# A change to a kernel

A Trainium2 kernel in raw Bass. Each change is traced through the code before it is run; then its result is given, and at the end why.

## The inputs

From the reference program:

~~~python
kernel_name = 'mk_xattn_ffn_d1_seqx_r4_92d52c'
~~~

The reference program's inputs, by name, type and shape:

~~~text
x: float32 [16, 256, 512]
ctx_2048: float32 [16, 256, 512]
L0_ffn_W1: float32 [2048, 512]
L0_ffn_W2: float32 [512, 2048]
~~~

## The kernel

This version passes the check below. Parts that the changes do not touch are left out, as marked.

~~~python
import concourse.bass as bass
from concourse import mybir
from contextlib import ExitStack
B, S, D = 16, 256, 512
HEADS = 8
DH = S // HEADS
F = 2048
P = 128
TILES = B * S // P
TH = P // DH
NC = D // P
UNITS = NC * TH
FC = F // D
FG = F // P
RING = 4
STACK = 16 * 3
EPS = 1e-5
# ... lines 18 to 23 stand in the diff
    def __init__(self, i, b, looped):
        self.i, self.b, self.looped = i, b, looped
    def has(self, off):
        return self.looped or 0 <= RING * self.i + self.b + off < TILES
    def at(self, per_tile, off, more):
        return self.i * (RING * per_tile) + (per_tile * (self.b + off) + more)
    def lap(self, off, each):
        return self.i * each + each * ((self.b + off) // RING + 1)
    def ring(self, off):
        return (self.b + off) % RING
def wait(engine, sem, slot, per_tile, off, more):
    value = slot.at(per_tile, off, more)
    if slot.looped or value > 0:
        engine.wait_ge(sem, value)
def wait_alone(engine, sem, slot, per_tile, off, more, passed):
    wait(engine, sem, slot, per_tile, off, more)
    if slot.looped:
        engine.sem_inc(passed, 1)
def build(nc, x, ctx_in, w1, w2, out):
    f32 = mybir.dt.float32
    f16 = mybir.dt.float16
    ALU = mybir.AluOpType
    ACT = mybir.ActivationFunctionType
    AX = mybir.AxisListType
# ... lines 48 to 51 left out
    w1_v = w1.rearrange("(g p) d -> p g d", p=P)
    w2_v = w2.rearrange("(g p) f -> p g f", p=P)
    stack = ExitStack()
    with stack:
        def sb(name, shape, dt):
            return stack.enter_context(nc.sbuf_tensor(name, shape, dt))
        def pb(name, shape, dt):
            return stack.enter_context(nc.psum_tensor(name, shape, dt))
        def sem(name):
            return stack.enter_context(nc.semaphore(name))
        xs = sb("xs", [P, RING, D], f32)
        xr = sb("xr", [P, 2, D], f32)
        cs = sb("cs", [P, RING, D], f32)
        xn = sb("xn", [P, 2, D], f32)
        qh = sb("qh", [P, 2, D], f16)
        ql = sb("ql", [P, 2, D], f16)
        kh = sb("kh", [P, 2, D], f16)
        kl = sb("kl", [P, 2, D], f16)
# ... lines 70 to 89 stand in the diff
        cparts = sb("cparts", [P, RING, 2, UNITS], f16)
        crow = sb("crow", [2 * UNITS, 2, P], f16)
        bn1 = sb("bn1", [P, RING, 6], f32)
        mv1 = sb("mv1", [P, RING, 2], f32)
        sm1 = sb("sm1", [P, RING, 8], f32)
        bn2 = sb("bn2", [P, RING, 6], f32)
        mv2 = sb("mv2", [P, RING, 2], f32)
        sm2 = sb("sm2", [P, RING, 8], f32)
        hmx = sb("hmx", [P, RING, FC], f32)
        sm3 = sb("sm3", [P, RING, 8], f32)
        wst = sb("wst", [P, 2, 12], f32)
        half = sb("half", [P, 1], f32)
        ones = sb("ones", [P, DH], f32)
        idf = sb("idf", [P, P], f32)
        idh = sb("idh", [P, P], f16)
        NEGMU, VEPS, RSTD, GABS, GALL, GC, INVG, ESC = range(8)
        AM, AMC, RQ, SQ, HZ = range(3, 8)
        HMAX, HS, HR, QS, FO = range(5)
        st = [pb(f"st{k}", [P, D], f32) for k in range(2)]
        mxp = [pb(f"mxp{k}", [P, D], f32) for k in range(2)]
        pv = pb("pv", [P, D], f32)
        dn = pb("dn", [P, D], f32)
        bank_a = pb("bank_a", [P, D], f32)
        bank_b = pb("bank_b", [P, D], f32)
        x_loaded = [sem(f"x_loaded{r}") for r in range(RING)]
        c_loaded = [sem(f"c_loaded{r}") for r in range(RING)]
        xr_loaded = [sem(f"xr_loaded{r}") for r in range(2)]
        k_stacked = [sem(f"k_stacked{r}") for r in range(RING)]
        q_stacked = [sem(f"q_stacked{r}") for r in range(RING)]
        c_stacked = [sem(f"c_stacked{r}") for r in range(RING)]
        y_stored = [sem(f"y_stored{r}") for r in range(2)]
        consts = sem("consts")
        consts0 = sem("consts0")
        passed = sem("passed")
        ln1 = sem("ln1")
        LN1 = 9
        ln1p = sem("ln1p")
        kh_done = sem("kh_done")
        qh_done = sem("qh_done")
        mx_done = sem("mx_done")
        max_done = sem("max_done")
        cpart_done = sem("cpart_done")
        ct_done = sem("ct_done")
        ct_evac = sem("ct_evac")
        vt_done = sem("vt_done")
        vt_evac = sem("vt_evac")
        st_done = sem("st_done")
# ... lines 137 to 144 stand in the diff
        f1_done = sem("f1_done")
        tanh_done = sem("tanh_done")
        gate_done = sem("gate_done")
        hmax = sem("hmax")
        HM = 9
        hq_done = sem("hq_done")
        ht_done = sem("ht_done")
        ht_evac = sem("ht_evac")
        f2_done = sem("f2_done")
        y_done = sem("y_done")
        w_loaded = [sem(f"w_loaded{k}") for k in range(2)]
# ... lines 156 to 163 left out
        def _(sp):
# ... lines 165 to 170 left out
            def run(slot, loads=True):
                if slot.has(2):
# ... lines 173 to 177 left out
                    wait(sp, ln1p, slot, 4, 2, 4)
                    for g, part in enumerate((qh, qh, ql)):
                        sp.dma_start(qs[DH * g:DH * (g + 1), r, :, :], part[:, k, :]).then_inc(q_stacked[r], 16)
                if slot.has(3) and loads:
                    load(slot, 3)
                if slot.has(0):
                    k = slot.ring(0) % 2
                    wait_alone(sp, ln2p, slot, 4, -2, 1, passed)
                    sp.dma_start(xr[:, k, :], x_t[slot.at(1, 0, 0), :, :]).then_inc(xr_loaded[k], 16)
                if slot.has(1):
                    r, k = slot.ring(1), slot.ring(1) % 2
                    wait(sp, ct_evac, slot, 1, 1, 1)
                    sp.dma_start(qs[3 * DH:3 * DH + 2, r, :, :].rearrange("o h m -> o (h m)"), crow[:, k, :]).then_inc(c_stacked[r], 16)
                if slot.has(-2):
                    wait_alone(sp, y_done, slot, 1, -2, 1, passed)
                    sp.dma_start(o_t[slot.at(1, -2, 0), :, :], ys[:, slot.ring(-2) % 2, :]).then_inc(y_stored[slot.ring(-2) % 2], 16)
            for r in range(2):
                sp.sem_inc(y_stored[r], 16)
# ... lines 196 to 206 stand in the diff
            with sp.Fori(0, LOOPS) as i:
                for b in range(2, 2 + RING):
                    run(Slot(i, b, True))
            for s in range(2 + LOOPS * RING, TILES + 2):
# ... lines 211 to 216 stand in the diff
            pool.memset(idh[:, :], 0.0).then_inc(consts0, 1)
            pool.memset(ones[:, :], 1.0).then_inc(consts, 1)
            pool.memset(half[:, :], -0.5).then_inc(consts, 1)
            pool.wait_ge(consts0, 2)
            for m in (idf, idh):
                pool.affine_select(out=m[:, :], in_=m[:, :], compare_op=ALU.not_equal, fill=1.0,
                                   base=0, pattern=[[-1, P]], channel_multiplier=1).then_inc(consts, 1)
# ... lines 224 to 267 stand in the diff
                pool.wait_ge(w_step, WS * k + 1)
                pool.partition_all_reduce(wst[:, k, 5:6], wst[:, k, 4:5], P, REDUCE_ADD).then_inc(w_sum, 1)
# ... lines 270 to 277 left out
        def _(act):
            def exp(slot, u):
                c, h = divmod(u, TH)
# ... lines 281 to 340 stand in the diff
                act.wait_ge(w_loaded[k], 16)
                for q in range(4):
                    if q + 4 * k:
                        act.wait_ge(w_abs, q + 4 * k)
                    act.activation(hu[:, :], wraw[:, q * F:(q + 1) * F], ACT.Abs,
                                   accum_out=wst[:, k, q:q + 1]).then_inc(w_abs, 1)
                for g in range(16):
                    bank = (bank_a, bank_b)[g % 2]
                    act.wait_ge(w_t, 16 * k + g + 1)
                    dst = w1t[:, :, g * P:(g + 1) * P] if k == 0 else w2t[:, g, :].rearrange("p (c t) -> p c t", t=P)
                    act.activation(dst, bank[:, :].rearrange("p (c t) -> p c t", t=P), ACT.Copy, bias=-MAGIC).then_inc(w_evac, 1)
# ... lines 352 to 355 left out
                    run(Slot(i, b, True))
            for s in range(30, TILES + 2):
# ... lines 358 to 445 stand in the diff
                sm = sm3[:, r, :]
                hz = sm2[:, r, HZ:HZ + 1]
                wait(dve, hmax, slot, HM, off, 4)
                dve.tensor_reduce(out=sm[:, HMAX:HMAX + 1], in_=hmx[:, r, :], axis=AX.X, op=ALU.max).then_inc(hmax, 1)
                wait(dve, hmax, slot, HM, off, 5)
                dve.tensor_scalar(sm[:, HS:HS + 1], sm[:, HMAX:HMAX + 1], hz, 1e-5, ALU.mult, ALU.max).then_inc(hmax, 1)
                wait(dve, hmax, slot, HM, off, 6)
                dve.reciprocal(sm[:, HR:HR + 1], sm[:, HS:HS + 1]).then_inc(hmax, 1)
# ... lines 454 to 493 stand in the diff
                n = [WS * k]
                def step(ins):
                    n[0] += 1
                    ins.then_inc(w_step, 1)
                dve.wait_ge(w_abs, 4 * (k + 1))
                w = wst[:, k, :]
                step(dve.tensor_reduce(out=w[:, 4:5], in_=w[:, 0:4], axis=AX.X, op=ALU.add))
                dve.wait_ge(w_sum, k + 1)
                step(dve.tensor_scalar(w[:, 6:7], w[:, 5:6], 1.0 / (F * D), 1e-5, ALU.mult, ALU.max))
                dve.wait_ge(w_step, n[0])
# ... lines 504 to 512 stand in the diff
            with dve.Fori(0, 7) as i:
                for b in range(2, 2 + RING):
# ... lines 515 to 518 left out
        def _(pe):
            pe.wait_ge(consts, 5)
            def scores(slot, u):
                c, h = divmod(u, TH)
                r = slot.ring(0)
                if u == 0:
                    pe.wait_ge(c_stacked[r], slot.lap(0, 16))
# ... lines 526 to 631 stand in the diff
                pe.wait_ge(w_step, WS * k + 6)
                for g in range(16):
                    n = 16 * k + g
                    bank = (bank_a, bank_b)[g % 2]
# ... lines 636 to 643 stand in the diff
            run(Slot(0, 1, False))
            with pe.Fori(0, 7) as i:
# ... lines 646 to 649 left out
def kernel(x, ctx_2048, L0_ffn_W1, L0_ffn_W2):
# ... lines 651 to 655 left out
    for name, a in (("x", x), ("ctx", ctx_2048), ("w1", L0_ffn_W1), ("w2", L0_ffn_W2)):
        arrays[name] = np.ascontiguousarray(a)
        args.append(nc.dram_tensor(name, a.shape, mybir.dt.from_np(arrays[name].dtype), kind="ExternalInput").ap())
    args.append(nc.dram_tensor("out", x.shape, mybir.dt.float32, kind="ExternalOutput").ap())
    build(nc, *args)
    return run_bass_kernel_spmd(nc, [arrays], core_ids=[0]).results[0]["out"]
~~~

## The check

Each version is built for the chip and then run in the instruction-level simulator with its race detector on. The run must end, and the outputs must be finite and agree with the reference within bounds. A version can fail by a data race, a semaphore race, a deadlock, NaN or inf, wrong values, a read of memory that it has not written, or a refusal by the build. The simulator fills memory that was never written with NaN and refuses most reads of bytes that still belong to an earlier tile. The race detector takes semaphore waits and drains, with what follows from them, as order. Queue order serves between TensorE's matmuls and transposes, except in the row-tile case below; on another engine it does not order a compute instruction's write after an earlier compute instruction's read, whatever the distance. It also counts as data races, when nothing orders them, two engines on one PSUM bank and 32-partition quadrant, reads included; two matmuls from different row tiles of one tiling mode into one bank and quadrant; and two Pool instructions in which different Q7 cores both read or both write the same 16 partitions, the cores being counted from each operand's start partition. A wait on an engine's compute instruction covers its earlier compute instructions. Most reads of SBUF or PSUM bytes last written under another tensor's name are refused, padding included.

## Change 1, to the kernel above

~~~diff
--- before.py
+++ after.py
@@ -18,6 +18,19 @@
 MAGIC = 12582912.0
 LEVELS = 127.0
 SCALE = DH ** -0.5
+PLAN = dict(
+    prepare=[-31], all_reduce=[-31], rstd=[-30], xn=[-30], key_scale=[-29], kh=[-28], qh=[-28], kl=[-27], ql=[-27],
+    maxima=list(range(-22, -6)),
+    vt=[-8], vt_evac=[-8], cparts=[-6], ct=[-5], ct_evac=[-5],
+    values=[5, 9, 13, 17], sums=[5, 6, 7, 8, 13, 14, 15, 16], denominators=[11, 19],
+    pv_evac=[18], invert=[20], attend=[21], residual=[22], norm2=[23], norm2b=[24], rstd2=[24], xn2=[24],
+    scale2=[26], quantise=[27], xqt=[28], xqt_evac=[28],
+    first=[29, 30, 31, 32], tanh=[29, 30, 31, 32], gate=[30, 31, 32, 33], hidden_max=[30, 31, 32, 33],
+    hidden_scale=[34], hidden_quantise=[35, 36, 37, 38], ht=[36, 37, 38, 39], ht_evac=[36, 37, 38, 39],
+    second=[37, 38, 39, 40], finish=[41],
+)
+def due(u, step):
+    return [(-(at // UNITS), n) for n, at in enumerate(PLAN[step]) if at % UNITS == u]
 REDUCE_MAX = bass.bass_isa.ReduceOp.max
 REDUCE_ADD = bass.bass_isa.ReduceOp.add
 class Slot:
@@ -70,20 +83,21 @@
         ks = sb("ks", [P, RING, TH, D], f16)
         qs = sb("qs", [P, RING, TH, D], f16)
         vt = sb("vt", [P, 2, NC, P], f32)
-        probs = sb("probs", [P, 2, TH, D], f32)
+        probs = sb("probs", [P, NC, TH, D], f32)
         pvs = sb("pvs", [P, 2, D], f32)
-        dns = sb("dns", [P, 2, D], f32)
+        dspread = sb("dspread", [P, D // DH, DH], f32)
+        rspread = sb("rspread", [P, D // DH], f32)
         rden = sb("rden", [P, D], f32)
         att = sb("att", [P, 2, D], f32)
         x1 = sb("x1", [P, RING, D], f32)
         xn2 = sb("xn2", [P, D], f32)
-        xqm = sb("xqm", [P, D], f32)
+        xqm = sb("xqm", [P, 2, D], f32)
         xqt = sb("xqt", [P, NC, P], f16)
         th = sb("th", [P, 2, D], f32)
         hu = sb("hu", [P, F], f32)
         hqt = sb("hqt", [P, FG, P], f16)
         ys = sb("ys", [P, 2, D], f32)
-        wraw = sb("wraw", [P, F * D // P], f32)
+        wraw = probs[:, :, :, :].rearrange("p c h m -> p (c h m)")
         w1t = sb("w1t", [P, NC, F], f16)
         w2t = sb("w2t", [P, FG, D], f16)
         mx = sb("mx", [P, RING, UNITS], f32)
@@ -137,8 +151,10 @@
         exp_done = sem("exp_done")
         pv_done = sem("pv_done")
         pv_evac = sem("pv_evac")
+        sum_done = sem("sum_done")
+        dn_done = sem("dn_done")
         ln2 = sem("ln2")
-        LN2 = 14
+        LN2 = 13
         ln2p = sem("ln2p")
         xqt_done = sem("xqt_done")
         xqt_evac = sem("xqt_evac")
@@ -196,11 +212,11 @@
             first = Slot(0, -3, False)
             load(first, 3)
             load(first, 4)
-            sp.dma_start(wraw[:, :].rearrange("p (g d) -> p g d", d=D), w1_v).then_inc(w_loaded[0], 16)
+            sp.dma_start(wraw.rearrange("p (g d) -> p g d", d=D), w1_v).then_inc(w_loaded[0], 16)
             run(Slot(0, -2, False), loads=False)
             run(Slot(0, -1, False))
             sp.wait_ge(w_t, 16)
-            sp.dma_start(wraw[:, :].rearrange("p (g f) -> p g f", f=F), w2_v).then_inc(w_loaded[1], 16)
+            sp.dma_start(wraw.rearrange("p (g f) -> p g f", f=F), w2_v).then_inc(w_loaded[1], 16)
             run(Slot(0, 0, False))
             run(Slot(0, 1, False))
             LOOPS = 6
@@ -211,6 +227,22 @@
                 run(Slot(LOOPS, s - LOOPS * RING, False))
             for r in range(2):
                 sp.wait_ge(y_stored[r], 16 * (TILES // 2 + 1))
+        def uses(*steps):
+            return sorted((PLAN[step][n], sem, per_tile, m) for step, n, sem, per_tile, m in steps)
+        BANK_A = uses(*[("ht", g, ht_evac, FC, g + 1) for g in range(FC)], ("vt", 0, vt_evac, 1, 1),
+                      ("ct", 0, ct_evac, 1, 1), ("xqt", 0, xqt_evac, 1, 1),
+                      ("first", 1, gate_done, FC, 2), ("first", 3, gate_done, FC, 4))
+        BANK_B = uses(("first", 0, gate_done, FC, 1), ("first", 2, gate_done, FC, 3), ("second", 0, y_done, 1, 1))
+        def bank_free(engine, users, slot, off, at):
+            before = []
+            for place, done, per_tile, m in users:
+                laps = (at - place - 1) // UNITS
+                before.append((place + UNITS * laps, laps, done, per_tile, m))
+            for back in range(3):
+                for place, laps, done, per_tile, m in sorted(before, key=lambda x: -x[0]):
+                    if slot.has(off + laps - back):
+                        wait(engine, done, slot, per_tile, off + laps - back, m)
+                        return
         @block.gpsimd
         def _(pool):
             pool.memset(idf[:, :], 0.0).then_inc(consts0, 1)
@@ -224,44 +256,74 @@
             pool.wait_ge(consts, 4)
             pool.memset(ks[3 * DH:P, :, :, :], -1.0).then_inc(consts, 1)
             pool.wait_ge(consts, 5)
+            def all_reduce(slot, off):
+                sm = sm1[:, slot.ring(off), :]
+                wait_alone(pool, ln1, slot, LN1, off, 2, passed)
+                pool.partition_all_reduce(sm[:, GALL:GALL + 1], sm[:, GABS:GABS + 1], P, REDUCE_MAX).then_inc(ln1p, 1)
+            def rstd(slot, off):
+                sm = sm1[:, slot.ring(off), :]
+                wait_alone(pool, ln1, slot, LN1, off, 5, passed)
+                pool.tensor_tensor(sm[:, RSTD:RSTD + 1], sm[:, VEPS:VEPS + 1], half[:, :], ALU.pow).then_inc(ln1p, 1)
+            def normalise(slot, off):
+                r, k = slot.ring(off), slot.ring(off) % 2
+                sm = sm1[:, r, :]
+                wait_alone(pool, ln1p, slot, 4, off, 2, passed)
+                wait_alone(pool, qh_done, slot, 1, off - 2, 1, passed)
+                pool.tensor_scalar(xn[:, k, :], xs[:, r, :], sm[:, NEGMU:NEGMU + 1], sm[:, RSTD:RSTD + 1],
+                                   ALU.add, ALU.mult).then_inc(ln1p, 1)
+            def query_low(slot, off):
+                k = slot.ring(off) % 2
+                wait_alone(pool, qh_done, slot, 1, off, 1, passed)
+                if slot.has(off - 2):
+                    pool.wait_ge(q_stacked[slot.ring(off - 2)], slot.lap(off - 2, STACK))
+                pool.tensor_tensor(ql[:, k, :], xn[:, k, :], qh[:, k, :], ALU.subtract).then_inc(ln1p, 1)
+            def pair_sum(slot, off, n):
+                pair, h = divmod(n, TH)
+                if h == 0:
+                    wait_alone(pool, pv_done, slot, NC, off, 2 * pair + 1, passed)
+                wait(pool, exp_done, slot, UNITS, off, TH * (2 * pair + 1) + h + 1)
+                pool.tensor_tensor(probs[:, 2 * pair, h, :], probs[:, 2 * pair, h, :], probs[:, 2 * pair + 1, h, :],
+                                   ALU.add).then_inc(sum_done, 1)
+            def residual(slot, off):
+                r = slot.ring(off)
+                wait_alone(pool, ln2, slot, LN2, off, 4, passed)
+                pool.wait_ge(xr_loaded[r % 2], slot.i * 32 + 16 * ((slot.b + off) // 2 + 1))
+                pool.tensor_tensor(x1[:, r, :], att[:, r % 2, :], xr[:, r % 2, :], ALU.add).then_inc(ln2p, 1)
+            def rstd2(slot, off):
+                sm = sm2[:, slot.ring(off), :]
+                wait(pool, ln2, slot, LN2, off, 8)
+                pool.tensor_tensor(sm[:, RSTD:RSTD + 1], sm[:, VEPS:VEPS + 1], half[:, :], ALU.pow).then_inc(ln2p, 1)
+            def normalise2(slot, off):
+                r = slot.ring(off)
+                sm = sm2[:, r, :]
+                wait_alone(pool, ln2p, slot, 4, off, 2, passed)
+                pool.tensor_scalar(xn2[:, :], x1[:, r, :], sm[:, NEGMU:NEGMU + 1], sm[:, RSTD:RSTD + 1],
+                                   ALU.add, ALU.mult).then_inc(ln2p, 1)
+            def quantise(slot, off):
+                r = slot.ring(off)
+                wait_alone(pool, ln2, slot, LN2, off, 12, passed)
+                pool.tensor_scalar(xqm[:, r % 2, :], xn2[:, :], sm2[:, r, SQ:SQ + 1], MAGIC, ALU.mult, ALU.add).then_inc(ln2p, 1)
+            def hidden_quantise(slot, off, g):
+                if g == 0:
+                    wait_alone(pool, hmax, slot, HM, off, 8, passed)
+                pool.tensor_scalar(hu[:, g * D:(g + 1) * D], hu[:, g * D:(g + 1) * D], sm3[:, slot.ring(off), QS:QS + 1], MAGIC,
+                                   ALU.mult, ALU.add).then_inc(hq_done, 1)
             def run(slot):
-                if slot.has(2):
-                    r, k = slot.ring(2), slot.ring(2) % 2
-                    sm = sm1[:, r, :]
-                    wait_alone(pool, ln1, slot, LN1, 2, 2, passed)
-                    pool.partition_all_reduce(sm[:, GALL:GALL + 1], sm[:, GABS:GABS + 1], P, REDUCE_MAX).then_inc(ln1p, 1)
-                    wait(pool, ln1, slot, LN1, 2, 5)
-                    pool.tensor_tensor(sm[:, RSTD:RSTD + 1], sm[:, VEPS:VEPS + 1], half[:, :], ALU.pow).then_inc(ln1p, 1)
-                    wait(pool, ln1p, slot, 4, 2, 2)
-                    wait_alone(pool, qh_done, slot, 1, 0, 1, passed)
-                    pool.tensor_scalar(xn[:, k, :], xs[:, r, :], sm[:, NEGMU:NEGMU + 1], sm[:, RSTD:RSTD + 1],
-                                       ALU.add, ALU.mult).then_inc(ln1p, 1)
-                if slot.has(-2):
-                    r = slot.ring(-2)
-                    wait_alone(pool, hmax, slot, HM, -2, 8, passed)
-                    for g in range(FC):
-                        pool.tensor_scalar(hu[:, g * D:(g + 1) * D], hu[:, g * D:(g + 1) * D], sm3[:, r, QS:QS + 1], MAGIC,
-                                           ALU.mult, ALU.add).then_inc(hq_done, 1)
-                if slot.has(2):
-                    r, k = slot.ring(2), slot.ring(2) % 2
-                    wait(pool, qh_done, slot, 1, 2, 1)
-                    if slot.looped or slot.has(0):
-                        pool.wait_ge(q_stacked[slot.ring(0)], slot.lap(0, STACK))
-                    pool.tensor_tensor(ql[:, k, :], xn[:, k, :], qh[:, k, :], ALU.subtract).then_inc(ln1p, 1)
-                if slot.has(-1):
-                    r = slot.ring(-1)
-                    sm = sm2[:, r, :]
-                    wait(pool, ln2, slot, LN2, -1, 5)
-                    pool.wait_ge(xr_loaded[r % 2], slot.i * 32 + 16 * ((slot.b - 1) // 2 + 1))
-                    pool.tensor_tensor(x1[:, r, :], att[:, r % 2, :], xr[:, r % 2, :], ALU.add).then_inc(ln2p, 1)
-                    wait(pool, ln2, slot, LN2, -1, 9)
-                    pool.tensor_tensor(sm[:, RSTD:RSTD + 1], sm[:, VEPS:VEPS + 1], half[:, :], ALU.pow).then_inc(ln2p, 1)
-                    wait_alone(pool, ln2p, slot, 4, -1, 2, passed)
-                    pool.tensor_scalar(xn2[:, :], x1[:, r, :], sm[:, NEGMU:NEGMU + 1], sm[:, RSTD:RSTD + 1],
-                                       ALU.add, ALU.mult).then_inc(ln2p, 1)
-                    wait(pool, ln2, slot, LN2, -1, 13)
-                    wait_alone(pool, xqt_done, slot, 1, -2, 1, passed)
-                    pool.tensor_scalar(xqm[:, :], xn2[:, :], sm[:, SQ:SQ + 1], MAGIC, ALU.mult, ALU.add).then_inc(ln2p, 1)
+                def each(step, do, numbered=False):
+                    for off, n in due(u, step):
+                        if slot.has(off):
+                            do(slot, off, n) if numbered else do(slot, off)
+                for u in range(UNITS):
+                    each("residual", residual)
+                    each("rstd2", rstd2)
+                    each("xn2", normalise2)
+                    each("quantise", quantise)
+                    each("hidden_quantise", hidden_quantise, True)
+                    each("all_reduce", all_reduce)
+                    each("rstd", rstd)
+                    each("xn", normalise)
+                    each("ql", query_low)
+                    each("sums", pair_sum, True)
             run(Slot(0, -2, False))
             run(Slot(0, -1, False))
             for k in range(2):
@@ -281,60 +343,66 @@
                 r = slot.ring(0)
                 if u == 0:
                     wait(act, ln1, slot, LN1, 0, 8)
-                if h == 0:
-                    wait(act, pv_done, slot, NC, 0, c - 1)
+                if u % (2 * TH) == 0:
+                    wait(act, dn_done, slot, 2, -1, c // 2 + 1)
                 wait(act, st_done, slot, UNITS, 0, u + 1)
-                act.activation(probs[:, c % 2, h, :], st[u % 2][:, :], ACT.Exp, scale=sm1[:, r, ESC:ESC + 1]).then_inc(exp_done, 1)
+                act.activation(probs[:, c, h, :], st[u % 2][:, :], ACT.Exp, scale=sm1[:, r, ESC:ESC + 1]).then_inc(exp_done, 1)
+            def values_evac(slot, off):
+                wait(act, pv_done, slot, NC, off, NC)
+                act.copy(pvs[:, slot.ring(off) % 2, :], pv[:, :]).then_inc(pv_evac, 1)
+            def key_high(slot, off):
+                r, k = slot.ring(off), slot.ring(off) % 2
+                if slot.has(off - 2):
+                    act.wait_ge(k_stacked[slot.ring(off - 2)], slot.lap(off - 2, STACK))
+                wait(act, ln1, slot, LN1, off, 7)
+                act.activation(kh[:, k, :], cs[:, r, :], ACT.Copy, scale=sm1[:, r, INVG:INVG + 1]).then_inc(kh_done, 1)
+            def query_high(slot, off):
+                k = slot.ring(off) % 2
+                if slot.has(off - 2):
+                    act.wait_ge(q_stacked[slot.ring(off - 2)], slot.lap(off - 2, STACK))
+                wait(act, ln1p, slot, 4, off, 3)
+                act.copy(qh[:, k, :], xn[:, k, :]).then_inc(qh_done, 1)
+            def hidden_evac(slot, off, g):
+                wait(act, ht_done, slot, FC, off, g + 1)
+                act.activation(hqt[:, NC * g:NC * (g + 1), :], bank_a[:, :].rearrange("p (c t) -> p c t", t=P),
+                               ACT.Copy, bias=-MAGIC).then_inc(ht_evac, 1)
+            def values_t_evac(slot, off):
+                wait(act, vt_done, slot, 1, off, 1)
+                wait(act, pv_done, slot, NC, off - 2, NC)
+                act.copy(vt[:, slot.ring(off) % 2, :, :], bank_a[:, :].rearrange("p (c t) -> p c t", t=P)).then_inc(vt_evac, 1)
+            def maxima_evac(slot, off):
+                wait(act, ct_done, slot, 1, off, 1)
+                if slot.has(off - 2):
+                    act.wait_ge(c_stacked[slot.ring(off - 2)], slot.lap(off - 2, 16))
+                act.copy(crow[:, slot.ring(off) % 2, :], bank_a[0:2 * UNITS, 0:P // 2].bitcast(f16)).then_inc(ct_evac, 1)
+            def tokens_evac(slot, off):
+                wait(act, xqt_done, slot, 1, off, 1)
+                act.activation(xqt[:, :, :], bank_a[:, :].rearrange("p (c t) -> p c t", t=P),
+                               ACT.Copy, bias=-MAGIC).then_inc(xqt_evac, 1)
+            def tanh(slot, off, fc):
+                bank = (bank_b, bank_a)[fc % 2]
+                wait(act, f1_done, slot, FC, off, fc + 1)
+                wait(act, gate_done, slot, FC, off, fc - 1)
+                if fc == 0:
+                    wait(act, ln2, slot, LN2, off, 13)
+                act.activation(th[:, fc % 2, :], bank[:, :], ACT.Tanh,
+                               scale=sm2[:, slot.ring(off), HZ:HZ + 1]).then_inc(tanh_done, 1)
             def run(slot):
+                def each(step, do, numbered=False):
+                    for off, n in due(u, step):
+                        if slot.has(off):
+                            do(slot, off, n) if numbered else do(slot, off)
                 for u in range(UNITS):
                     if slot.has(0):
                         exp(slot, u)
-                    if slot.has(-1) and u == 2:
-                        k = slot.ring(-1) % 2
-                        wait(act, pv_done, slot, NC, -1, NC)
-                        act.copy(pvs[:, k, :], pv[:, :]).then_inc(pv_evac, 1)
-                        act.copy(dns[:, k, :], dn[:, :]).then_inc(pv_evac, 1)
-                    if slot.has(2) and u == 3:
-                        r, k = slot.ring(2), slot.ring(2) % 2
-                        if slot.has(0):
-                            act.wait_ge(k_stacked[slot.ring(0)], slot.lap(0, STACK))
-                        wait(act, ln1, slot, LN1, 2, 7)
-                        act.activation(kh[:, k, :], cs[:, r, :], ACT.Copy, scale=sm1[:, r, INVG:INVG + 1]).then_inc(kh_done, 1)
-                    if slot.has(2) and u == 4:
-                        k = slot.ring(2) % 2
-                        if slot.has(0):
-                            act.wait_ge(q_stacked[slot.ring(0)], slot.lap(0, STACK))
-                        wait(act, ln1p, slot, 4, 2, 3)
-                        act.copy(qh[:, k, :], xn[:, k, :]).then_inc(qh_done, 1)
-                    if slot.has(-2) and 3 <= u < 3 + FC:
-                        g = u - 3
-                        wait(act, ht_done, slot, FC, -2, g + 1)
-                        act.activation(hqt[:, NC * g:NC * (g + 1), :], bank_a[:, :].rearrange("p (c t) -> p c t", t=P),
-                                       ACT.Copy, bias=-MAGIC).then_inc(ht_evac, 1)
-                    if slot.has(1) and u == 7:
-                        k = slot.ring(1) % 2
-                        wait(act, vt_done, slot, 1, 1, 1)
-                        wait(act, pv_done, slot, NC, -1, NC)
-                        act.copy(vt[:, k, :, :], bank_a[:, :].rearrange("p (c t) -> p c t", t=P)).then_inc(vt_evac, 1)
-                    if slot.has(1) and u == 9:
-                        k = slot.ring(1) % 2
-                        wait(act, ct_done, slot, 1, 1, 1)
-                        if slot.has(-1):
-                            act.wait_ge(c_stacked[slot.ring(-1)], slot.lap(-1, 16))
-                        act.copy(crow[:, k, :], bank_a[0:2 * UNITS, 0:P // 2].bitcast(f16)).then_inc(ct_evac, 1)
-                    if slot.has(-1) and u == 10:
-                        wait(act, xqt_done, slot, 1, -1, 1)
-                        act.activation(xqt[:, :, :], bank_a[:, :].rearrange("p (c t) -> p c t", t=P),
-                                       ACT.Copy, bias=-MAGIC).then_inc(xqt_evac, 1)
-                    if slot.has(-1) and 11 <= u < 11 + FC:
-                        fc = u - 11
-                        bank = (bank_b, bank_a)[fc % 2]
-                        wait(act, f1_done, slot, FC, -1, fc + 1)
-                        wait(act, gate_done, slot, FC, -1, fc - 1)
-                        if fc == 0:
-                            wait(act, ln2, slot, LN2, -1, 14)
-                        act.activation(th[:, fc % 2, :], bank[:, :], ACT.Tanh,
-                                       scale=sm2[:, slot.ring(-1), HZ:HZ + 1]).then_inc(tanh_done, 1)
+                    each("pv_evac", values_evac)
+                    each("ct_evac", maxima_evac)
+                    each("kh", key_high)
+                    each("qh", query_high)
+                    each("ht_evac", hidden_evac, True)
+                    each("vt_evac", values_t_evac)
+                    each("xqt_evac", tokens_evac)
+                    each("tanh", tanh, True)
             run(Slot(0, -2, False))
             run(Slot(0, -1, False))
             for k in range(2):
@@ -358,88 +426,87 @@
                 run(Slot(7, s - 28, False))
         @block.vector
         def _(dve):
-            def prepare(slot):
-                r = slot.ring(2)
+            def prepare(slot, off):
+                r = slot.ring(off)
                 sm = sm1[:, r, :]
-                dve.wait_ge(x_loaded[r], slot.lap(2, 16))
+                dve.wait_ge(c_loaded[r], slot.lap(off, 16))
+                dve.wait_ge(x_loaded[r], slot.lap(off, 16))
                 dve.bn_stats(bn1[:, r, :], xs[:, r, :]).then_inc(ln1, 1)
-                dve.wait_ge(c_loaded[r], slot.lap(2, 16))
                 dve.tensor_reduce(out=sm[:, GABS:GABS + 1], in_=cs[:, r, :], axis=AX.X, op=ALU.max,
                                   apply_absolute_value=True).then_inc(ln1, 1)
-                wait_alone(dve, ln1, slot, LN1, 2, 1, passed)
+                wait_alone(dve, ln1, slot, LN1, off, 1, passed)
                 dve.bn_aggr(mv1[:, r, :], bn1[:, r, :]).then_inc(ln1, 1)
-                wait(dve, ln1, slot, LN1, 2, 3)
+                wait(dve, ln1, slot, LN1, off, 3)
                 dve.tensor_scalar(sm[:, NEGMU:NEGMU + 1], mv1[:, r, 0:1], -1.0, None, ALU.mult).then_inc(ln1, 1)
                 dve.tensor_scalar(sm[:, VEPS:VEPS + 1], mv1[:, r, 1:2], EPS, None, ALU.add).then_inc(ln1, 1)
-            def key_scale(slot):
-                r = slot.ring(2)
-                sm = sm1[:, r, :]
-                wait(dve, ln1p, slot, 4, 2, 1)
+            def key_scale(slot, off):
+                sm = sm1[:, slot.ring(off), :]
+                wait(dve, ln1p, slot, 4, off, 1)
                 dve.tensor_scalar(sm[:, GC:GC + 1], sm[:, GALL:GALL + 1], 1e-30, None, ALU.max).then_inc(ln1, 1)
-                wait(dve, ln1, slot, LN1, 2, 6)
+                wait(dve, ln1, slot, LN1, off, 6)
                 dve.reciprocal(sm[:, INVG:INVG + 1], sm[:, GC:GC + 1]).then_inc(ln1, 1)
                 dve.tensor_scalar(sm[:, ESC:ESC + 1], sm[:, GC:GC + 1], SCALE, None, ALU.mult).then_inc(ln1, 1)
-            def key_low(slot):
-                r, k = slot.ring(2), slot.ring(2) % 2
-                wait(dve, kh_done, slot, 1, 2, 1)
+            def key_low(slot, off):
+                r, k = slot.ring(off), slot.ring(off) % 2
+                wait(dve, kh_done, slot, 1, off, 1)
                 dve.scalar_tensor_tensor(out=kl[:, k, :], in0=cs[:, r, :], scalar=sm1[:, r, INVG:INVG + 1],
                                          in1=kh[:, k, :], op0=ALU.mult, op1=ALU.subtract).then_inc(ln1, 1)
-            def maximum(slot, u):
-                off, m = (1, u + 8) if u < 8 else (2, u - 8)
-                if not slot.has(off):
-                    return
+            def maximum(slot, off, m):
+                c, h = divmod(m, TH)
                 wait(dve, mx_done, slot, UNITS, off, m + 1)
-                c, h = divmod(m, TH)
-                dve.reduce_max(mx[:, slot.ring(off), NC * h + c:NC * h + c + 1], mxp[u % 2][:, :], axis=AX.X).then_inc(max_done, 1)
-            def maximum_parts(slot):
-                r = slot.ring(1)
-                wait(dve, max_done, slot, UNITS, 1, UNITS)
+                dve.reduce_max(mx[:, slot.ring(off), NC * h + c:NC * h + c + 1], mxp[m % 2][:, :], axis=AX.X).then_inc(max_done, 1)
+            def maximum_parts(slot, off):
+                r = slot.ring(off)
+                wait(dve, max_done, slot, UNITS, off, UNITS)
                 dve.tensor_copy(cparts[:, r, 0, :], mx[:, r, :]).then_inc(cpart_done, 1)
-                wait(dve, cpart_done, slot, 2, 1, 1)
+                wait(dve, cpart_done, slot, 2, off, 1)
                 dve.tensor_tensor(cparts[:, r, 1, :], mx[:, r, :], cparts[:, r, 0, :], ALU.subtract).then_inc(cpart_done, 1)
-            def invert(slot, q):
-                k = slot.ring(-1) % 2
-                w = slice(q * P, (q + 1) * P)
-                wait(dve, pv_evac, slot, 2, -1, 2)
-                dve.reciprocal(rden[:, w], dns[:, k, w]).then_inc(ln2, 1)
-            def attend(slot):
-                k = slot.ring(-1) % 2
-                wait(dve, ln2, slot, LN2, -1, 4)
+            def invert(slot, off):
+                wait(dve, dn_done, slot, 2, off, 2)
+                dve.transpose(dspread[:, :, :].rearrange("p a b -> p (a b)"), dn[:, :]).then_inc(ln2, 1)
+                wait(dve, ln2, slot, LN2, off, 1)
+                dve.reciprocal(rspread[:, :], dspread[:, :, 0]).then_inc(ln2, 1)
+                wait(dve, ln2, slot, LN2, off, 2)
+                dve.transpose(rden[:, :], rspread[:, :].unsqueeze(2).to_broadcast([P, D // DH, DH])).then_inc(ln2, 1)
+            def attend(slot, off):
+                k = slot.ring(off) % 2
+                wait(dve, pv_evac, slot, 1, off, 1)
+                wait(dve, ln2, slot, LN2, off, 3)
                 dve.tensor_tensor(att[:, k, :], pvs[:, k, :], rden[:, :], ALU.mult).then_inc(ln2, 1)
-            def norm2(slot):
-                r = slot.ring(-1)
+            def norm2(slot, off):
+                r = slot.ring(off)
+                wait(dve, ln2p, slot, 4, off, 1)
+                dve.bn_stats(bn2[:, r, :], x1[:, r, :]).then_inc(ln2, 1)
+            def norm2b(slot, off):
+                r = slot.ring(off)
                 sm = sm2[:, r, :]
-                wait(dve, ln2p, slot, 4, -1, 1)
-                dve.bn_stats(bn2[:, r, :], x1[:, r, :]).then_inc(ln2, 1)
-                wait_alone(dve, ln2, slot, LN2, -1, 6, passed)
+                wait_alone(dve, ln2, slot, LN2, off, 5, passed)
                 dve.bn_aggr(mv2[:, r, :], bn2[:, r, :]).then_inc(ln2, 1)
-                wait(dve, ln2, slot, LN2, -1, 7)
+                wait(dve, ln2, slot, LN2, off, 6)
                 dve.tensor_scalar(sm[:, NEGMU:NEGMU + 1], mv2[:, r, 0:1], -1.0, None, ALU.mult).then_inc(ln2, 1)
                 dve.tensor_scalar(sm[:, VEPS:VEPS + 1], mv2[:, r, 1:2], EPS, None, ALU.add).then_inc(ln2, 1)
-            def scale2(slot):
-                r = slot.ring(-1)
+            def scale2(slot, off):
+                r = slot.ring(off)
                 sm = sm2[:, r, :]
-                wait(dve, ln2p, slot, 4, -1, 3)
+                wait(dve, ln2p, slot, 4, off, 3)
                 dve.tensor_reduce(out=sm[:, AM:AM + 1], in_=xn2[:, :], axis=AX.X, op=ALU.max,
                                   apply_absolute_value=True).then_inc(ln2, 1)
-                wait(dve, ln2, slot, LN2, -1, 10)
+                wait(dve, ln2, slot, LN2, off, 9)
                 dve.tensor_scalar(sm[:, AMC:AMC + 1], sm[:, AM:AM + 1], 1e-5, None, ALU.max).then_inc(ln2, 1)
-                wait(dve, ln2, slot, LN2, -1, 11)
+                wait(dve, ln2, slot, LN2, off, 10)
                 dve.reciprocal(sm[:, RQ:RQ + 1], sm[:, AMC:AMC + 1]).then_inc(ln2, 1)
-                wait(dve, ln2, slot, LN2, -1, 12)
+                wait(dve, ln2, slot, LN2, off, 11)
                 dve.tensor_scalar(sm[:, SQ:SQ + 1], sm[:, RQ:RQ + 1], LEVELS, None, ALU.mult).then_inc(ln2, 1)
                 dve.tensor_scalar(sm[:, HZ:HZ + 1], sm[:, AMC:AMC + 1], wst[:, 0, 8:9], None, ALU.mult).then_inc(ln2, 1)
-            def gate(slot, fc):
-                r = slot.ring(-1)
+            def gate(slot, off, fc):
                 bank = (bank_b, bank_a)[fc % 2]
                 w = slice(fc * D, (fc + 1) * D)
-                wait(dve, tanh_done, slot, FC, -1, fc + 1)
-                wait(dve, ht_done, slot, FC, -2, fc + 1)
+                wait(dve, tanh_done, slot, FC, off, fc + 1)
                 dve.scalar_tensor_tensor(out=hu[:, w], in0=th[:, fc % 2, :], scalar=1.0, in1=bank[:, :],
                                          op0=ALU.add, op1=ALU.mult).then_inc(gate_done, 1)
-            def hidden_max(slot, fc):
-                wait(dve, gate_done, slot, FC, -1, fc + 1)
-                dve.tensor_reduce(out=hmx[:, slot.ring(-1), fc:fc + 1], in_=hu[:, fc * D:(fc + 1) * D], axis=AX.X, op=ALU.max,
+            def hidden_max(slot, off, fc):
+                wait(dve, gate_done, slot, FC, off, fc + 1)
+                dve.tensor_reduce(out=hmx[:, slot.ring(off), fc:fc + 1], in_=hu[:, fc * D:(fc + 1) * D], axis=AX.X, op=ALU.max,
                                   apply_absolute_value=True).then_inc(hmax, 1)
             def hidden_scale(slot, off):
                 r = slot.ring(off)
@@ -454,40 +521,33 @@
                 wait(dve, hmax, slot, HM, off, 7)
                 dve.tensor_scalar(sm[:, QS:QS + 1], sm[:, HR:HR + 1], LEVELS, hz, ALU.mult, ALU.mult).then_inc(hmax, 1)
                 dve.tensor_scalar(sm[:, FO:FO + 1], sm[:, HS:HS + 1], wst[:, 1, 8:9], None, ALU.mult).then_inc(hmax, 1)
-            def finish(slot):
-                r, k = slot.ring(-2), slot.ring(-2) % 2
-                wait(dve, f2_done, slot, FC, -2, FC)
-                wait(dve, hmax, slot, HM, -2, 9)
-                dve.wait_ge(y_stored[k], slot.i * 32 + 16 * ((slot.b - 2) // 2 + 1))
+            def finish(slot, off):
+                r, k = slot.ring(off), slot.ring(off) % 2
+                wait(dve, f2_done, slot, FC, off, FC)
+                wait(dve, hmax, slot, HM, off, 9)
+                dve.wait_ge(y_stored[k], slot.i * 32 + 16 * ((slot.b + off) // 2 + 1))
                 dve.scalar_tensor_tensor(out=ys[:, k, :], in0=bank_b[:, :], scalar=sm3[:, r, FO:FO + 1],
                                          in1=x1[:, r, :], op0=ALU.mult, op1=ALU.add).then_inc(y_done, 1)
             def run(slot):
+                def each(step, do, numbered=False):
+                    for off, n in due(u, step):
+                        if slot.has(off):
+                            do(slot, off, n) if numbered else do(slot, off)
                 for u in range(UNITS):
-                    maximum(slot, u)
-                    if u == 0 and slot.has(-2):
-                        hidden_scale(slot, -2)
-                    if u == 0 and slot.has(2):
-                        prepare(slot)
-                    if u == 1 and slot.has(2):
-                        key_scale(slot)
-                    if u in (3, 4) and slot.has(-1):
-                        invert(slot, 2 * (u - 3))
-                        invert(slot, 2 * (u - 3) + 1)
-                    if u == 4 and slot.has(2):
-                        key_low(slot)
-                    if u == 5 and slot.has(-1):
-                        attend(slot)
-                    if u == 7 and slot.has(-1):
-                        norm2(slot)
-                    if u == 8 and slot.has(1):
-                        maximum_parts(slot)
-                    if u == 8 and slot.has(-2):
-                        finish(slot)
-                    if u == 9 and slot.has(-1):
-                        scale2(slot)
-                    if 12 <= u < 12 + FC and slot.has(-1):
-                        gate(slot, u - 12)
-                        hidden_max(slot, u - 12)
+                    each("maxima", maximum, True)
+                    each("cparts", maximum_parts)
+                    each("hidden_scale", hidden_scale)
+                    each("norm2b", norm2b)
+                    each("scale2", scale2)
+                    each("finish", finish)
+                    each("gate", gate, True)
+                    each("invert", invert)
+                    each("attend", attend)
+                    each("norm2", norm2)
+                    each("hidden_max", hidden_max, True)
+                    each("key_scale", key_scale)
+                    each("kl", key_low)
+                    each("prepare", prepare)
             run(Slot(0, -2, False))
             run(Slot(0, -1, False))
             for k in range(2):
@@ -504,9 +564,9 @@
                 step(dve.reciprocal(w[:, 7:8], w[:, 6:7]))
                 step(dve.tensor_scalar(w[:, 8:9], w[:, 6:7], (0.5 if k == 0 else 1.0) / LEVELS, None, ALU.mult))
                 dve.wait_ge(w_step, n[0])
-                step(dve.tensor_scalar(wraw[:, :], wraw[:, :], w[:, 7:8], 1.0, ALU.mult, ALU.min))
+                step(dve.tensor_scalar(wraw, wraw, w[:, 7:8], 1.0, ALU.mult, ALU.min))
                 dve.wait_ge(w_step, n[0])
-                step(dve.tensor_scalar(wraw[:, :], wraw[:, :], -1.0, MAGIC, ALU.max, ALU.add))
+                step(dve.tensor_scalar(wraw, wraw, -1.0, MAGIC, ALU.max, ALU.add))
                 dve.memset(w[:, 9:10], 0.0).then_inc(w_step, 1)
             run(Slot(0, 0, False))
             run(Slot(0, 1, False))
@@ -526,106 +586,90 @@
                 wait(pe, exp_done, slot, UNITS, 0, u - 1)
                 pe.matmul(st[u % 2][:, :], ks[0:3 * DH + 2, r, h, c * P:(c + 1) * P], qs[0:3 * DH + 2, r, h, :],
                           start=True, stop=True).then_inc(st_done, 1)
-            def maxima(slot, u):
-                off, m = (1, u + 8) if u < 8 else (2, u - 8)
-                if not slot.has(off):
-                    return
+            def maxima(slot, off, m):
                 c, h = divmod(m, TH)
                 r = slot.ring(off)
                 if m == 0:
                     pe.wait_ge(k_stacked[r], slot.lap(off, STACK))
                     pe.wait_ge(q_stacked[r], slot.lap(off, STACK))
                 wait(pe, max_done, slot, UNITS, off, m - 1)
-                pe.matmul(mxp[u % 2][:, :], qs[0:3 * DH, r, h, c * P:(c + 1) * P], ks[0:3 * DH, r, h, :],
+                pe.matmul(mxp[m % 2][:, :], qs[0:3 * DH, r, h, c * P:(c + 1) * P], ks[0:3 * DH, r, h, :],
                           start=True, stop=True).then_inc(mx_done, 1)
             def values(slot, off, c):
                 k = slot.ring(off) % 2
                 wait(pe, exp_done, slot, UNITS, off, TH * (c + 1))
                 if c == 0:
                     wait(pe, vt_evac, slot, 1, off, 1)
-                    wait(pe, pv_evac, slot, 2, off, 0)
+                    wait(pe, pv_evac, slot, 1, off, 0)
                 for h in range(TH):
-                    pe.matmul(pv[DH * h:DH * (h + 1), :], vt[:, k, c, h:P:TH], probs[:, c % 2, h, :],
-                              start=(c == 0), stop=(c == NC - 1), skip_group_check=True)
-                for h in range(TH):
-                    last = pe.matmul(dn[DH * h:DH * (h + 1), :], ones[:, :], probs[:, c % 2, h, :],
+                    last = pe.matmul(pv[DH * h:DH * (h + 1), :], vt[:, k, c, h:P:TH], probs[:, c, h, :],
                                      start=(c == 0), stop=(c == NC - 1), skip_group_check=True)
                 last.then_inc(pv_done, 1)
-            def hidden_transpose(slot, g):
-                wait(pe, hq_done, slot, FC, -2, g + 1)
-                if g == 0:
-                    wait(pe, gate_done, slot, FC, -2, FC)
-                else:
-                    wait(pe, ht_evac, slot, FC, -2, g)
+            def denominators(slot, off, pair):
+                wait(pe, sum_done, slot, 2 * TH, off, TH * (pair + 1))
+                if pair == 0:
+                    wait(pe, ln2, slot, LN2, off - 1, 1)
+                for h in range(TH):
+                    last = pe.matmul(dn[DH * h:DH * (h + 1), :], ones[:, :], probs[:, 2 * pair, h, :],
+                                     start=(pair == 0), stop=(pair == 1), skip_group_check=True)
+                last.then_inc(dn_done, 1)
+            def hidden_transpose(slot, off, g):
+                wait(pe, hq_done, slot, FC, off, g + 1)
+                bank_free(pe, BANK_A, slot, off, PLAN["ht"][g])
                 for j in range(NC):
                     last = pe.transpose(bank_a[:, j * P:(j + 1) * P], hu[:, (NC * g + j) * P:(NC * g + j + 1) * P], idf[:, :])
                 last.then_inc(ht_done, 1)
-            def second(slot, g):
-                wait(pe, ht_evac, slot, FC, -2, g + 1)
+            def second(slot, off, g):
+                wait(pe, ht_evac, slot, FC, off, g + 1)
+                if g == 0:
+                    bank_free(pe, BANK_B, slot, off, PLAN["second"][0])
                 for j in range(NC):
                     f = NC * g + j
                     last = pe.matmul(bank_b[:, :], hqt[:, f, :], w2t[:, f, :], start=(f == 0), stop=(f == FG - 1))
                 last.then_inc(f2_done, 1)
-            def values_transpose(slot):
-                r = slot.ring(1)
-                pe.wait_ge(c_loaded[r], slot.lap(1, 16))
-                if slot.has(-2):
-                    wait(pe, ht_evac, slot, FC, -2, FC)
-                elif slot.has(0):
-                    wait(pe, ct_evac, slot, 1, 0, 1)
-                if slot.has(-1) and not slot.has(-2):
-                    wait(pe, xqt_evac, slot, 1, -2, 1)
+            def values_transpose(slot, off):
+                r = slot.ring(off)
+                pe.wait_ge(c_loaded[r], slot.lap(off, 16))
+                bank_free(pe, BANK_A, slot, off, PLAN["vt"][0])
                 for j in range(NC):
                     last = pe.transpose(bank_a[:, j * P:(j + 1) * P], cs[:, r, j * P:(j + 1) * P], idf[:, :])
                 last.then_inc(vt_done, 1)
-            def maxima_transpose(slot):
-                wait(pe, cpart_done, slot, 2, 1, 2)
-                wait(pe, vt_evac, slot, 1, 1, 1)
-                pe.transpose(bank_a[0:2 * UNITS, 0:P // 2].bitcast(f16), cparts[:, slot.ring(1), :, :].rearrange("p a b -> p (a b)"),
+            def maxima_transpose(slot, off):
+                wait(pe, cpart_done, slot, 2, off, 2)
+                bank_free(pe, BANK_A, slot, off, PLAN["ct"][0])
+                pe.transpose(bank_a[0:2 * UNITS, 0:P // 2].bitcast(f16), cparts[:, slot.ring(off), :, :].rearrange("p a b -> p (a b)"),
                              idh[:, :]).then_inc(ct_done, 1)
-            def tokens_transpose(slot):
-                wait(pe, ln2p, slot, 4, -1, 4)
-                if slot.has(1):
-                    wait(pe, ct_evac, slot, 1, 1, 1)
-                elif slot.has(-2):
-                    wait(pe, ht_evac, slot, FC, -2, FC)
+            def tokens_transpose(slot, off):
+                wait(pe, ln2p, slot, 4, off, 4)
+                bank_free(pe, BANK_A, slot, off, PLAN["xqt"][0])
                 for j in range(NC):
-                    last = pe.transpose(bank_a[:, j * P:(j + 1) * P], xqm[:, j * P:(j + 1) * P], idf[:, :])
+                    last = pe.transpose(bank_a[:, j * P:(j + 1) * P], xqm[:, slot.ring(off) % 2, j * P:(j + 1) * P], idf[:, :])
                 last.then_inc(xqt_done, 1)
-            def first(slot, fc):
-                bank = (bank_b, bank_a)[fc % 2]
+            def first(slot, off, fc):
+                bank, users = ((bank_b, BANK_B), (bank_a, BANK_A))[fc % 2]
                 if fc == 0:
-                    wait(pe, xqt_evac, slot, 1, -1, 1)
-                    if slot.has(-2):
-                        wait(pe, y_done, slot, 1, -2, 1)
-                if fc >= 2:
-                    wait(pe, gate_done, slot, FC, -1, fc - 1)
+                    wait(pe, xqt_evac, slot, 1, off, 1)
+                bank_free(pe, users, slot, off, PLAN["first"][fc])
                 for j in range(NC):
                     last = pe.matmul(bank[:, :], xqt[:, j, :], w1t[:, j, fc * D:(fc + 1) * D], start=(j == 0), stop=(j == NC - 1))
                 last.then_inc(f1_done, 1)
             def run(slot):
+                def each(step, do, numbered=False):
+                    for off, n in due(u, step):
+                        if slot.has(off):
+                            do(slot, off, n) if numbered else do(slot, off)
                 for u in range(UNITS):
                     if slot.has(0):
                         scores(slot, u)
-                    maxima(slot, u)
-                    if u == 1 and slot.has(-1):
-                        values(slot, -1, NC - 1)
-                    if u in (5, 9, 13) and slot.has(0):
-                        values(slot, 0, (u - 5) // 4)
-                    if slot.has(-2):
-                        if 3 <= u < 3 + FC:
-                            hidden_transpose(slot, u - 3)
-                        if 4 <= u < 4 + FC:
-                            second(slot, u - 4)
-                    if u == 7 and slot.has(1):
-                        values_transpose(slot)
-                    if u == 9 and slot.has(1):
-                        maxima_transpose(slot)
-                    if slot.has(-1):
-                        if u == 10:
-                            tokens_transpose(slot)
-                        if 11 <= u < 11 + FC:
-                            first(slot, u - 11)
+                    each("maxima", maxima, True)
+                    each("values", values, True)
+                    each("denominators", denominators, True)
+                    each("ct", maxima_transpose)
+                    each("ht", hidden_transpose, True)
+                    each("second", second, True)
+                    each("vt", values_transpose)
+                    each("xqt", tokens_transpose)
+                    each("first", first, True)
             run(Slot(0, -2, False))
             run(Slot(0, -1, False))
             for k in range(2):
@@ -636,8 +680,8 @@
                     if n >= 2:
                         pe.wait_ge(w_evac, n - 1)
                     for j in range(NC):
-                        src = wraw[:, g * D + j * P:g * D + (j + 1) * P] if k == 0 else wraw[:, j * F + g * P:j * F + (g + 1) * P]
-                        last = pe.transpose(bank[:, j * P:(j + 1) * P], src, idf[:, :])
+                        at = g * D + j * P if k == 0 else j * F + g * P
+                        last = pe.transpose(bank[:, j * P:(j + 1) * P], wraw[:, at:at + P], idf[:, :])
                     last.then_inc(w_t, 1)
             pe.wait_ge(w_evac, 32)
             run(Slot(0, 0, False))
~~~

### Trace

1. Hunks in order.
- PLAN and `due`: a time table in units of 16. Step at `at` runs at u = at % 16, for tile slot - at//16.
- Buffers: `probs` goes from 2 to NC chunks, `dns` goes, `dspread` and `rspread` come, `xqm` doubles, `wraw` becomes a view of `probs`.
- Semaphores: `sum_done` and `dn_done` are new, LN2 goes from 14 to 13.
- SP: the two weight DMAs use the view.
- `bank_free`: computed waits for `bank_a` and `bank_b`.
- Pool, ACT, DVE, PE: steps split and re-placed; Pool pair sums; denominators are two PE groups; DVE reads `dn` by transposes.

2. Sizes. DH = 256/8 = 32, TH = 4, NC = 4, UNITS = 16, TILES = 32. New `probs` holds 4·4·512 = 8192 floats, exactly F·D/P = 8192. SBUF: minus 32 KiB `wraw`, plus 16 KiB `probs`, minus 4 KiB `dns`, plus about 4 KiB for `dspread`, `rspread` and `xqm`. It shrinks.

3. Does the first exp overwrite weights still being read? ACT has waited `w_t` up to 32 before `Slot(0, 0)`, so every PE transpose out of the view is finished, and these followed the DVE writes. The view carries the name `probs`, so no foreign-name read arises. Closed.

4. Placement. maxima: -22..-17 are u 10..15 for tile s+2, -16..-7 are u 0..9 for s+1. values: u 5, 9, 13 for tile s, u 1 for s-1. sums: u 5..8, 13..15, then u 0 next slot. denominators: u 11 and u 3. first: u 13, 14, 15, then u 0 of the next slot. The last slot 33 has tile 31 at off -2, so every step runs for every tile.

5. `probs` reuse. Tile t, u=0 waits `dn_done` 2(t-1)+1; u=8 waits 2(t-1)+2. The pair 0 group at 11 follows values 0 and 1 (5, 9) on PE and waits `sum_done`, so Pool's reads are covered. Pair 1 at 19 follows values 3 at 17. Tile 0 gives -1 and 0, skipped.

6. Can Pool add into chunk 2·pair before PE reads it? `pair_sum` at h=0 waits `pv_done` 4t+2·pair+1: chunk 0 for pair 0, chunk 2 for pair 1. It also waits exp unit 4(2·pair+1)+h+1: units 5..8 and 13..16. The odd chunk is only read. Closed.

7. `dn`. Pair 0 of t waits `ln2` 13(t-1)+1, which is the transpose that reads the bank; DVE waits `dn_done` 2t+2. Each h writes its own quadrant, with start at pair 0 and stop at pair 1. Only PE and DVE touch it, so no collision.

8. The arithmetic of `invert`. All 32 rows of quadrant h equal the sum for column m. The Trainium skill gives DVE transpose as independent 32×32 blocks: dspread[32h+b, a, ·] = dn(h, 32a+b). Taking index 0 and inverting gives rspread[32h+b, a]. Broadcasting and transposing gives rden[32h+c, 32a+b] = 1/dn(h, 32a+b). Right. Is the second operand legal? Its input is a [P,16,32] view with step 0 and the output is [P,512]; element counts agree at 512. Whether the builder wants equal ranks is not printed; this remains a risk. A PSUM read by DVE is allowed and the write goes to SBUF. Every new tensor is fully written before its read.

9. `ln2` count: invert 1, 2, 3; attend 4; bn_stats 5; aggr 6; NEGMU 7; VEPS 8; AM 9; AMC 10; RQ 11; SQ 12; HZ 13. Waits: attend 3, residual 4, norm2b 5 and 6, rstd2 8, scale2 9, 10, 11, quantise 12, tanh 13. All match. Tile t ends at 26 and t+1 starts at 36, so the order is monotone. Rewrites of `dspread`, `rspread` and `rden` follow waits on 3 of the last tile, 1 and 2 of this one.

10. Removed waits. Gate lost `ht_done` of the previous tile: `tanh_done` t implies `f1_done` t, and PE issued ht t-1 (units 20..23) before first t (29); order is held. Quantise lost `xqt_done`: `xqm[t%2]` was last read for t-2; `ln2` 12 of t comes after DVE's gate of t-2, which followed first t-2 and its transpose. `xn2`: the wait on `ln2p` 4t+2 covers quantise t-1, and rstd2's wait on `ln2` covers scale2 t-1. Closed.

11. `pvs[t%2]` against attend t-2: ACT waited `ln2` 13 of t-1 in tanh at unit 13, before the evac at 18. PE values c=0 waits `pv_evac` t, the previous tile's copy.

12. Banks. Bank A residues: ht 4..7, vt 8, ct 11, xqt 12, first 14 and 0; distinct. vt at -8 gives ht3 with laps -3, tile off-3: at s=2 tile 0, real. ht0 waits `gate_done` 4 of its tile; xqt waits ct two laps on; first 3 waits gate 2. Bank B: first 0 waits `y_done` of tile off-1, first 2 waits gate 1, second waits gate 3. At s=0, vt of tile 1 falls through missing users to `ct_evac` of tile 0. In the epilogue, missing tiles drop likewise. The weight transposes follow `w_step`, hence `w_abs`, hence ACT's earlier evacuation of bank A.

13. Single-buffer reuse. `hqt` t is written after `ht_done` t, issued after second t-1. `xqt` t is written after `xqt_done` t, issued after first 3 of t-1. `mxp[m%2]` waits `max_done` 16t+m-1. `qs` for s+2: Pool's ql follows sums of s-1, hence exp and scores of s-2. The load and key-stack waits of SP are left out.

14. u=5: PE values 0 needs exp 4; Pool sum needs that. Pool residual u6 needs attend u5, which needs invert u4 and PE u3, which needs Pool u0. Norm2 u7, norm2b and rstd2 u8, scale2 u10, quantise u11, xqt u12, first u13. ACT exp u8 needs PE u3. PE u11 needs Pool u8 and DVE u4. PE ht u4 needs Pool u3, which needs DVE u2. finish u9 needs PE u8. Every edge points backwards in time, or within one unit in PE, ACT, DVE order. No cycle. SP: stack u5, ct_evac u11 after `y_done` u9 of the same slot; both progress.

15. Semaphore sense. Each counter has one incrementing engine and one tile order (`ln1p` 1, 2, 3 at -31, -30, -30 and 4 at -27). Looped values at s=2 refer only to tiles ≥ 0.

16. Weighing. No unordered access or cycle was found. The riskiest new access is the reuse of `probs` by exp, closed by `wait(act, dn_done, slot, 2, -1, c // 2 + 1)`. The residual doubt is the builder's view of the broadcast transpose. The forecast is a pass.

Verdict before the run: it passes the check (chance of passing: 77 in 100).

### Result

The version passed the check.

## Why change 1 passed

A near version failed with a data race:

~~~text
RaceCondition: Single-core race (core 0)
READ(sm3) without proper synchronization with prior op WRITE(sm3) which is DVE instruction #1741, but this READ is only synchronized with DVE instructions through #1740.
Prior Instruction I-3076 : DVE TensorScalarPtr out=[dt.float32@sm3_set+28:[[32, 128], [1, 1]]] in=[dt.float32@sm3_set+25:[[32, 128], [1, 1]], dt.float32@wst_set+20:[[24, 128], [1, 1]]] op0=AluOpType.mult reverse0=False op1=AluOpType.bypass reverse1=False apply_transpose=False is_tensor_scalar_addr=False is_scalar_tensor_tensor=False is_tensor_tensor_scan=False negate_second_output=False  update:S[hmax]++1
[cut]
~~~

From that version to this one:

~~~diff
--- before.py
+++ after.py
@@ -525,4 +525,5 @@
                 r, k = slot.ring(off), slot.ring(off) % 2
                 wait(dve, f2_done, slot, FC, off, FC)
+                wait(dve, hmax, slot, HM, off, 9)
                 dve.wait_ge(y_stored[k], slot.i * 32 + 16 * ((slot.b + off) // 2 + 1))
                 dve.scalar_tensor_tensor(out=ys[:, k, :], in0=bank_b[:, :], scalar=sm3[:, r, FO:FO + 1],
~~~

The place the near version shows to be fragile is the read of column `FO` in `finish`. `hidden_scale` makes `hmax` increments 5 to 9 of each tile: `HMAX`, `HS`, `HR`, `QS`, then `FO`. Pool's `hidden_quantise` waits only for 8, and the transposes, `second` and `f2_done` follow from that. So along this chain `wait(dve, f2_done, slot, FC, off, FC)` brings order through the `QS` write and not through `FO`, one DVE instruction later.

The near version lacked `wait(dve, hmax, slot, HM, off, 9)`. Its message fits exactly: the write at `sm3` element 28, which is ring 3, column `FO` (`in` at element 25, column `HS`, times `wst`), is DVE #1741, and the read is ordered only through #1740. The passing version has that wait.

In a full slot, other DVE waits on its own later work stand between units 2 and 9, for example `ln2` in `invert` at unit 4 and `norm2b` at unit 8, and they cover `FO` too. In slot 33 tile 32 does not exist, so those waits drop out. The race is likely there, though the message does not name the slot.

The deciding rule is the checker's: semaphore waits give order, and a wait on an instruction covers earlier ones only. The Trainium skill's VectorE page likewise says that the DRAIN does not make a same-engine read-after-write safe. The near version on a chip: not run.

The trace in hindsight. The forecast was right. Steps 5 to 7 and 9 to 12 carried it, closing `probs`, `dn`, the `ln2` count and the banks. No step counted `hmax` or looked at the `FO` read in `finish`, the one risk that the near version shows to be real; the reasons for the pass are incomplete there.

Step 14's closing claim, that every edge is backwards or "within one unit in PE, ACT, DVE order", leaves out Pool: `rstd2` at unit 8 waits for `ln2` 8, which DVE's `norm2b` makes in that same unit, and `pair_sum` at unit 5 waits for PE's `values` of that unit. With Pool placed last in the order there is still no cycle among the four compute engines.

Step 15 is false: "Each counter has one incrementing engine". `passed` is incremented by SP, Pool and DVE through `wait_alone`, and `y_stored` by `sp.sem_inc` and by DMAs; no printed line waits on `passed`.

Step 8's doubt about the builder and the broadcast transpose input is settled: the build took it and the values agreed. Step 13 rested partly on left-out SP lines.

To carry over. When steps are spread over a schedule, check for each column written late in a chain whether the reader's waits reach that very increment or only the one before it. Repeat the check in the last slots, where waits belonging to absent tiles drop out.
